# A change to a kernel

A Trainium2 kernel in raw Bass. Each change is traced through the code before it is run; then its result is given, and at the end why.

## The inputs

From the reference program:

~~~python
kernel_name = 'mk_gnn_preln_d4_gnn_r8_104db3'
~~~

The reference program's inputs, by name, type and shape:

~~~text
x: float32 [6250, 128]
src: int32 [106250]
dst: int32 [106250]
edge_weight: float32 [106250]
L0_gnn_Wq: float32 [128, 128]
L0_gnn_bq: float32 [128]
L0_gnn_Wk: float32 [128, 128]
L0_gnn_bk: float32 [128]
L0_gnn_Wv: float32 [128, 128]
L0_gnn_bv: float32 [128]
L0_gnn_Ws: float32 [128, 128]
L0_gnn_bs: float32 [128]
L0_gnn_Wg: float32 [384, 1]
L0_gnn_bg: float32 [1]
L0_gnn_gamma: float32 [128]
L0_gnn_beta: float32 [128]
L0_gnn_alpha: float32 []
L1_gnn_mlp_w1: float32 [256, 64]
L1_gnn_mlp_b1: float32 [64]
L1_gnn_mlp_w2: float32 [64, 1]
L1_gnn_mlp_b2: float32 [1]
L1_gnn_conv_w: float32 [128, 128]
L1_gnn_conv_b: float32 [128]
L2_gnn_W1: float32 [128, 128]
L2_gnn_b1: float32 [128]
L2_gnn_W2: float32 [128, 128]
L2_gnn_b2: float32 [128]
L3_gnn_W: float32 [4, 128, 32]
L3_gnn_a_l: float32 [4, 32, 1]
L3_gnn_a_r: float32 [4, 32, 1]
L3_gnn_bias: float32 [128]
~~~

## The kernel

This version passes the check below. Parts that the changes do not touch are left out, as marked.

~~~python
import concourse.bass as bass
from concourse import mybir
from contextlib import ExitStack
fp32 = mybir.dt.float32
bf16 = mybir.dt.bfloat16
i32 = mybir.dt.int32
ALU = mybir.AluOpType
ACT = mybir.ActivationFunctionType
AX = mybir.AxisListType.X
P = 128
N = 6250
E = 106250
# ... lines 13 to 18 left out
TB = 8
# ... lines 20 to 23 left out
ROWS = NPAD + P
GB = 7
GROUPS = NB // GB
DVE_TILES = 2
# ... lines 28 to 49 left out
def gnn_kernel(nc, a, out):
# ... lines 51 to 70 left out
    with ctx:
        x_nat = sb("x_nat", [P, NB, F])
        keep = sb("keep", [P, NB, F])
        acc = sb("acc", [P, 2, ROWS])
# ... lines 75 to 207 left out
        def score_pass(layer):
# ... lines 209 to 211 left out
            with Phase(nc) as cx:
# ... lines 213 to 223 left out
                s_hot = sem(cx, L + "s_hot")
# ... lines 225 to 228 left out
                if layer == 1:
# ... lines 230 to 236 left out
                    dlo, dhi = acc[:, 0, 0:T], acc[:, 1, 0:T]
# ... lines 238 to 260 left out
                with nc.Block() as block:
# ... lines 262 to 303 left out
                    def _(pe):
                        def turn(n, b):
                            pe.wait_ge(s_hot, n + 1)
# ... lines 307 to 367 left out
                    def _(dve):
# ... lines 369 to 381 left out
                        onehot(hot[:, 0], 0).then_inc(s_hot, 1)
                        def meet(n, b, i):
                            rb = rows[:, b * TB:(b + 1) * TB, :]
                            dve.wait_ge(s_tr, n + 1)
                            onehot(hot[:, 1 - b], n + 1).then_inc(s_hot, 1)
# ... lines 387 to 455 left out
        def softmax(layer):
            scale, eps = (SCALE, 0.0) if layer == 0 else (1.0, 1e-8)
            with Phase(nc) as cx:
                L = f"x{layer}_"
                dchunk = sb(L + "dchunk", [P, CE + 2], i32, cx)
                room = acc[:].rearrange("p k n -> p (k n)")
# ... lines 462 to 499 left out
                        for j in range(CT):
                            last = nc.tensor.transpose(pB[:, j, :], by_chunk[:, j], ident[:])
                        last.then_inc(s_turn, 1)
                        pe.wait_ge(s_whole, 1)
                        for k in range(2):
                            last = nc.tensor.matmul(pR[0:1, k * P:(k + 1) * P], whole[:, k:k + 1], ident[:],
                                                    start=True, stop=True)
                        last.then_inc(s_rowg, 1)
                        for k, (buf, at) in enumerate(ends):
                            pe.wait_ge(s_end, k + 1)
                            nc.tensor.matmul(pR[0:1, 2 * P:3 * P], buf[:, at:at + 1], ident[:], start=True, stop=True
                                             ).then_inc(s_row, 1)
                            pe.wait_ge(s_car, k + 1)
                            o = k % 2
                            nc.tensor.matmul(pR[:, 3 * P:3 * P + 1], carry[0:1, k, o:o + P], one[0:1, :],
                                             start=True, stop=True).then_inc(s_init, 1)
                        pe.wait_ge(s_w, 1)
                        for j in range(CT):
                            last = nc.tensor.transpose(pB[:, j, :], lg[:, j * P:(j + 1) * P], ident[:])
                        last.then_inc(s_back, 1)
                    @block.scalar
                    def _(act_e):
                        act_e.wait_ge(s_turn, 1)
                        for j in range(0, CT, 4):
                            m = min(4, CT - j)
                            last = nc.scalar.activation(lg[:, j * P:(j + m) * P].rearrange("p (j e) -> p j e", e=P),
                                                        pB[:, j:j + m, :], ACT.Copy)
                        last.then_inc(s_lg, 1)
                        act_e.wait_ge(s_diff, 1)
                        nc.scalar.activation(lg[:], lg[:], ACT.Exp, scale=scale).then_inc(s_exp, 1)
                        act_e.wait_ge(s_back, 1)
                        for j in range(0, CT, 4):
                            m = min(4, CT - j)
                            nc.scalar.activation(by_chunk[:, j:j + m], pB[:, j:j + m, :], ACT.Copy)
                    @block.vector
                    def _(dve):
                        c = Chain(dve, s_c)
                        dve.wait_ge(s_dc, 16 * H)
                        c.link(nc.vector.tensor_tensor(same, dchunk[:, 0:CE + 1], dchunk[:, 1:CE + 2], ALU.is_equal))
                        nc.vector.tensor_reduce(whole[:, 0:1], same[:, 0:CE], AX, ALU.min)
                        nc.vector.tensor_reduce(whole[:, 1:2], same[:, 1:CE + 1], AX, ALU.min).then_inc(s_whole, 1)
                        nc.vector.tensor_scalar(brk, same, 1.0, BIG, ALU.subtract, ALU.mult)
                        nc.vector.memset(carry[:], -BIG)
                        dve.wait_ge(s_rowg, 1)
                        c.link(nc.vector.tensor_copy(rowg[:].rearrange("p k n -> p (k n)"), pR[0:1, 0:2 * P]))
                        c.link(nc.vector.tensor_scalar(rowp[:], rowg[:], 1.0, BIG, ALU.subtract, ALU.mult))
                        c.link(nc.vector.memset(carry[:, 2, :], 0.0))
                        def segment_scan(k, out, data, marks, rows_, op0, op1, start):
                            back = k % 2
                            m = marks[:, 1:CE + 1] if back else marks[:, 0:CE]
                            rev = (lambda ap: ap[:, ::-1]) if back else (lambda ap: ap)
                            nc.vector.tensor_tensor_scan(rev(out), rev(m), rev(data), start, op0, op1
                                                         ).then_inc(s_end, 1)
                            dve.wait_ge(s_row, k + 1)
                            row = pR[0:1, 2 * P:3 * P]
                            to = carry[:, k, 0:P] if back else carry[:, k, 1:P + 1]
                            nc.vector.tensor_tensor_scan(rev(to), rev(rows_[:, back, :]), rev(row), start, op0, op1
                                                         ).then_inc(s_car, 1)
                            dve.wait_ge(s_init, k + 1)
                            c.link(nc.vector.tensor_copy(init[:, k:k + 1], pR[:, 3 * P:3 * P + 1]))
                            c.link(nc.vector.tensor_tensor_scan(rev(out), rev(m), rev(data), init[:, k:k + 1],
                                                                op0, op1))
                        dve.wait_ge(s_lg, 1)
                        segment_scan(0, fw, lg[:], brk, rowp, ALU.add, ALU.max, -BIG)
                        segment_scan(1, bw[:], fw, brk, rowp, ALU.add, ALU.max, -BIG)
                        nc.vector.tensor_tensor(lg[:], lg[:], bw[:], ALU.subtract).then_inc(s_diff, 1)
                        dve.wait_ge(s_exp, 1)
                        segment_scan(2, fw, lg[:], same, rowg, ALU.mult, ALU.add, 0.0)
                        segment_scan(3, bw[:], fw, brk, rowp, ALU.add, ALU.max, -BIG)
                        if eps:
                            c.link(nc.vector.tensor_scalar(bw[:], bw[:], eps, None, ALU.add))
                        c.link(nc.vector.reciprocal(bw[:], bw[:]))
                        nc.vector.tensor_tensor(lg[:], lg[:], bw[:], ALU.mult).then_inc(s_w, 1)
        def aggregate(name, weights):
            gather = weights is None
            with Phase(nc) as cx:
                L = name + "_"
                hot = sb(L + "hot", [P, 2, TB, P], fp32, cx)
                rows = sb(L + "rows", [P, 2 * TB, F], fp32, cx)
                wrow = rows if gather else sb(L + "wrow", [P, 2 * TB, F], fp32, cx)
# ... lines 580 to 586 stand in the diff
                s_sum = sem(cx, L + "s_sum")
                s_free = s_sum if gather else s_wrow
                s_add = sem(cx, L + "s_add")
                if weights == "edge":
                    line = sb(L + "line", [P, 2, TB * P], fp32, cx)
                    hot_lo = sb(L + "hot_lo", [P, 2, TB * P], bf16, cx)
                    hot_hi = sb(L + "hot_hi", [P, 2, TB, NB], fp32, cx)
                    hi_i = sb(L + "hi_i", [P, T], i32, cx)
                    hi_f = score[:, T:2 * T]
                    wedge = sb(L + "wedge", [P, 2, TB], fp32, cx)
                    pS = ps(cx, L + "pS", [P, 2, TB, F // 2])[:, :, :, 0:NB]
                    s_line = [sem(cx, L + f"s_line{b}") for b in range(2)]
                    s_dist = sem(cx, L + "s_dist")
                    s_lo = sem(cx, L + "s_lo")
                    s_look = sem(cx, L + "s_look")
                    part = sb(L + "part", [P, 3, NB], bf16, cx)
                    rest = sb(L + "rest", [P, 2, NB], fp32, cx)
                    s_split = sem(cx, L + "s_split")
                    s_hi = sem(cx, L + "s_hi")
                    s_pick = sem(cx, L + "s_pick")
                    s_picked = sem(cx, L + "s_picked")
                    s_wedge = sem(cx, L + "s_wedge")
                def weigh(n, b):
                    half = slice(b * TB, (b + 1) * TB)
                    if weights == "head":
                        return nc.gpsimd.tensor_tensor(wrow[:, half, :].rearrange("p t (h d) -> p t h d", d=D),
                                                       rows[:, half, :].rearrange("p t (h d) -> p t h d", d=D),
                                                       of_batch(n).unsqueeze(3).to_broadcast([P, TB, H, D]), ALU.mult)
                    return nc.gpsimd.tensor_tensor(wrow[:, half, :], rows[:, half, :],
                                                   wedge[:, b].unsqueeze(2).to_broadcast([P, TB, F]), ALU.mult)
                with nc.Block() as block:
                    @block.gpsimd
                    def _(pool):
                        pool.sem_inc(s_wrow, 2)
                        if not gather:
                            with pool.Fori(0, ROUNDS) as i:
                                for b in range(2):
                                    if weights == "edge":
                                        pool.wait_ge(s_wedge, i * 2 + b + 1)
                                    pool.wait_ge(s_sum, i * 2 + b + 1)
                                    pool.wait_ge(s_rows[b], 16)
                                    pool.wait_ge(s_rows[b], i * 16 + 16)
                                    weigh(i * 2 + b, b).then_inc(s_wrow, 1)
                        if gather:
                            for n in range(BATCHES):
                                b = n % 2
                                pool.wait_ge(s_free, n + 1)
                                for u in range(TB):
                                    t = n * TB + u
                                    nc.gpsimd.indirect_dma_start(
                                        rows[:, b * TB + u, :], None, tab_row,
                                        bass.IndirectOffsetOnAxis(src_idx[:, t:t + 1], 0)).then_inc(s_rows[b], 16)
                    @block.sync
                    def _(sp):
                        if not gather:
                            with sp.Fori(0, ROUNDS) as i:
                                for b in range(2):
                                    sp.wait_ge(s_free, i * 2 + b + 1)
                                    sp.dma_start(rows[:, b * TB:(b + 1) * TB, :],
                                                 spill[:, bass.ds((i * 2 + b) * TB, TB), :]).then_inc(s_rows[b], 16)
                    @block.tensor
                    def _(pe):
                        def look_up(n, b):
                            pe.wait_ge(s_lo, n + 1)
                            pe.wait_ge(s_picked, n + 1)
                            for u in range(TB):
                                for k in range(3):
                                    last = nc.tensor.matmul(pS[:, b, u, :], hot_lo[:, b, u * P:(u + 1) * P],
# ... lines 655 to 665 stand in the diff
                                                        start=True, stop=True)
                            last.then_inc(s_sum, 1)
                        if weights == "edge":
                            pe.sem_inc(s_picked, 2)
                            pe.wait_ge(s_split, 7)
                            look_up(0, 0)
                            with pe.Fori(0, ROUNDS - 1) as i:
                                look_up(i * 2 + 1, 1)
                                sum_up(i * 2, 0, i)
                                look_up(i * 2 + 2, 0)
                                sum_up(i * 2 + 1, 1, i)
                            look_up(BATCHES - 1, 1)
                            sum_up(BATCHES - 2, 0, ROUNDS - 1)
                            sum_up(BATCHES - 1, 1, ROUNDS - 1)
                        else:
                            with pe.Fori(0, ROUNDS) as i:
                                for b in range(2):
                                    sum_up(i * 2 + b, b, i)
                    @block.scalar
                    def _(act_e):
                        def hot_part(n, b):
                            act_e.wait_ge(s_sum, n + 1)
                            for u in range(by_dve, TB):
                                last = nc.scalar.activation(hot[:, b, u, :], iota[:], ACT.Square, scale=-1.0,
                                                            bias=local[:, bass.ds(n * TB + u, 1)])
                            last.then_inc(s_square, 1)
# ... lines 692 to 698 stand in the diff
                        if weights == "edge":
                            def load_line(n, b):
                                nc.scalar.dma_start(line[:, b, :], bass.AP(
                                    tensor=src_lo.tensor, offset=n * (TB * P), ap=[[0, P], [1, TB * P]])
                                ).then_inc(s_line[b], 16)
                            def hot_low(n, b, i, more):
                                act_e.wait_ge(s_line[b], i * 16 + 16)
                                act_e.wait_ge(s_look, n + 1)
                                nc.scalar.activation(hot_lo[:, b], line[:, b], ACT.Square, bias=minus_p[:]
                                                     ).then_inc(s_dist, 1)
                                act_e.wait_ge(s_dist, n + 1)
                                nc.scalar.activation(hot_lo[:, b], hot_lo[:, b], ACT.Relu, scale=-1.0, bias=one[:]
                                                     ).then_inc(s_lo, 1)
                                if more:
                                    load_line(n + 2, b)
                                hot_part(n, b)
                            act_e.sem_inc(s_look, 2)
                            for b in range(2):
                                load_line(b, b)
                            with act_e.Fori(0, ROUNDS - 1) as i:
                                for b in range(2):
                                    hot_low(i * 2 + b, b, i, True)
                            for b in range(2):
                                hot_low(BATCHES - 2 + b, b, ROUNDS - 1, False)
                    @block.vector
# ... lines 724 to 729 stand in the diff
                                nc.vector.tensor_tensor(
                                    hot_hi[:, b], iota[:, 0:NB].unsqueeze(1).to_broadcast([P, TB, NB]),
                                    hi_f[:, bass.ds(n * TB, TB)].unsqueeze(2).to_broadcast([P, TB, NB]),
                                    ALU.is_equal).then_inc(s_hi, 1)
                                dve.wait_ge(s_look, n + 3)
                                dve.wait_ge(s_hi, n + 1)
                                nc.vector.tensor_tensor(hot_hi[:, b], hot_hi[:, b], pS[:, b], ALU.mult
                                                        ).then_inc(s_pick, 1)
                                dve.wait_ge(s_pick, n + 1)
                                dve.wait_ge(s_wrow, n + 1)
                                nc.vector.tensor_reduce(wedge[:, b], hot_hi[:, b], AX, ALU.add).then_inc(s_picked, 1)
                                dve.wait_ge(s_picked, n + 3)
                                nc.vector.tensor_tensor(wedge[:, b], wedge[:, b], score[:, bass.ds(n * TB, TB)],
                                                        ALU.mult).then_inc(s_wedge, 1)
                        def add_windows(n, b):
                            dve.load(regs, base[0:1, bass.ds(n * TB, TB)])
                            dve.wait_ge(s_sum, n + 3)
                            for u in range(TB):
                                at = dve.snap(regs[u], min_val=0, max_val=N)
                                dve.wait_ge(s_add, n * TB + u + 1)
                                nc.vector.tensor_tensor(acc[:, u % 2, bass.ds(at, P)], acc[:, u % 2, bass.ds(at, P)],
                                                        pA[:, b, u, :], ALU.add).then_inc(s_add, 1)
                        dve.sem_inc(s_sum, 2)
                        if weights == "edge":
                            c = Chain(dve, s_split)
                            c.link(nc.vector.tensor_copy(part[:, 0, :], dinv[:, 0:NB]))
                            c.link(nc.vector.tensor_tensor(rest[:, 0, :], dinv[:, 0:NB], part[:, 0, :], ALU.subtract))
                            c.link(nc.vector.tensor_copy(part[:, 1, :], rest[:, 0, :]))
                            c.link(nc.vector.tensor_tensor(rest[:, 1, :], rest[:, 0, :], part[:, 1, :], ALU.subtract))
                            c.link(nc.vector.tensor_copy(part[:, 2, :], rest[:, 1, :]))
                            c.link(nc.vector.tensor_scalar(hi_i[:], src_idx[:], 7, None, ALU.logical_shift_right))
                            c.link(nc.vector.tensor_copy(hi_f, hi_i[:]))
                        nc.vector.memset(acc[:], 0.0).then_inc(s_add, 2)
                        prepare(0, 0)
                        with dve.Fori(0, ROUNDS - 1) as i:
                            prepare(i * 2 + 1, 1)
                            add_windows(i * 2, 0)
                            prepare(i * 2 + 2, 0)
                            add_windows(i * 2 + 1, 1)
                        prepare(BATCHES - 1, 1)
                        add_windows(BATCHES - 2, 0)
                        add_windows(BATCHES - 1, 1)
        def node_phase(kind):
            cols = w_of[kind].shape[1] if kind in w_of else 0
            sums = kind != "in"
            own = {"gcn": keep, "mid": keep, "gat": keep, "out": x_nat}.get(kind)
            norms = {"gate": 2, "mid": 0, "out": 0}.get(kind, 1)
            slabbed = kind in ("in", "gate", "gat")
            SW = {"in": 3 * F, "gate": 2 * F, "gat": F + 2 * H}.get(kind, 1)
            RING = 4
            with Phase(nc) as cx:
                L = kind + "_"
                xin = sb(L + "xin", [P, 2, GB, F], fp32, cx)
                hb = sb(L + "hb", [P, 2, GB, F], fp32, cx)
                tmp = sb(L + "tmp", [P, GB, F], fp32, cx)
                tm2 = sb(L + "tm2", [P, GB, F], fp32, cx)
                gskip = sb(L + "gskip", [P, 2, GB, F], fp32, cx) if kind == "gate" else None
                accs = sb(L + "accs", [P, 2, GB * P], fp32, cx)
                hT = sb(L + "hT", [P, GB * P], fp32, cx)
                stats = sb(L + "stats", [P, GB, 6], fp32, cx)
                mv = sb(L + "mv", [P, GB, 2], fp32, cx)
                rss = sb(L + "rss", [P, 2, 2, GB], fp32, cx)
                nbs = sb(L + "nbs", [P, 2, 2, GB], fp32, cx)
                spacer = sb(L + "spacer", [P, 1], fp32, cx)
                z = sb(L + "z", [P, 2, GB], fp32, cx)
                slab = sb(L + "slab", [P, 2, GB, SW], fp32, cx)
                pA = ps(cx, L + "pA", [P, 8, P])
                pH = ps(cx, L + "pH", [P, 8, P])
                pG = ps(cx, L + "pG", [P, RING, 4 * F])
                s_c = sem(cx, L + "s_c")
                s_stage = sem(cx, L + "s_stage")
                s_sums = sem(cx, L + "s_sums")
                s_read = sem(cx, L + "s_read")
                s_var = sem(cx, L + "s_var")
                s_std = sem(cx, L + "s_std")
                s_nb = sem(cx, L + "s_nb")
                s_n1 = sem(cx, L + "s_n1")
                s_z = sem(cx, L + "s_z")
                s_gate = sem(cx, L + "s_gate")
                s_skip = sem(cx, L + "s_skip")
                s_h = sem(cx, L + "s_h")
                s_ht = sem(cx, L + "s_ht")
                s_hT = sem(cx, L + "s_hT")
                s_mm = sem(cx, L + "s_mm")
                s_ev = sem(cx, L + "s_ev")
                s_st = [sem(cx, L + f"s_st{b}") for b in range(2)]
                s_x = sem(cx, L + "s_x")
                def rows_of(table, g, c0, c1):
                    return table[0:NPAD, c0:c1].rearrange("(b p) c -> p b c", p=P)[:, bass.ds(g * GB, GB), :]
                stores = {"in": [(tab_qv, 0, 2 * F, 0), (tab_k, 0, F, 2 * F)],
                          "gate": [(tab_ax, 0, F // 2 + F, 0), (tab_b, 0, F // 2, F // 2 + F)],
                          "gcn": [(tab_row, 0, F, 0)], "mid": [(tab_row, 0, F, 0)],
                          "gat": [(tab_wh, 0, F + H, 0), (tab_er, 0, H, F + H)], "out": []}[kind]
                def groups(eng, body):
                    with eng.Fori(0, (GROUPS - 3) // 2) as i:
                        for b in range(2):
                            body(i * 2 + b, b, i)
                    for g in range(GROUPS - 3, GROUPS):
                        body(g, g % 2, g // 2)
                def there(g, n=0):
                    return not isinstance(g, int) or g + n < GROUPS
                assert GROUPS % 2 == 1
                with nc.Block() as block:
                    @block.sync
                    def _(sp):
                        sp.sem_inc(s_st[0], 16)
                        sp.sem_inc(s_st[1], 16)
                        sp.sem_inc(s_ht, 2)
                        sp.sem_inc(s_hT, 1)
                        sp.sem_inc(s_mm, GB)
                        sp.sem_inc(s_sums, 1)
                        sp.sem_inc(s_read, 1)
                        sp.sem_inc(s_ev, RING)
                        def store(g, b, i):
                            if kind == "out":
                                sp.wait_ge(s_x, g + 1)
# ... lines 846 to 874 left out
                    def _(ae):
                        def stage(g):
                            if sums:
                                ae.wait_ge(s_sums, g + 1)
                                nc.scalar.activation(accs[:], acc[:, :, bass.ds(g * (GB * P), GB * P)], ACT.Copy
# ... lines 880 to 1060 left out
        aggregate("sum0", "head")
# ... lines 1062 to 1064 left out
        aggregate("sum1", "edge")
# ... lines 1066 to 1072 left out
        aggregate("sum4", "head")
# ... lines 1074 to 1105 left out
~~~

## The check

Each version is built for the chip and then run in the instruction-level simulator with its race detector on. The run must end, and the outputs must be finite and agree with the reference within bounds. A version can fail by a data race, a semaphore race, a deadlock, NaN or inf, wrong values, a read of memory that it has not written, or a refusal by the build. The simulator fills memory that was never written with NaN and refuses most reads of bytes that still belong to an earlier tile. The race detector takes semaphore waits and drains, with what follows from them, as order. Queue order serves between TensorE's matmuls and transposes, except in the row-tile case below; on another engine it does not order a compute instruction's write after an earlier compute instruction's read, whatever the distance. It also counts as data races, when nothing orders them, two engines on one PSUM bank and 32-partition quadrant, reads included; two matmuls from different row tiles of one tiling mode into one bank and quadrant; and two Pool instructions in which different Q7 cores both read or both write the same 16 partitions, the cores being counted from each operand's start partition. A wait on an engine's compute instruction covers its earlier compute instructions. Most reads of SBUF or PSUM bytes last written under another tensor's name are refused, padding included.

## Change 1, to the kernel above

~~~diff
--- before.py
+++ after.py
@@ -580,7 +580,7 @@
                 pA = ps(cx, L + "pA", [P, 2, TB, P])
                 s_rows = [sem(cx, L + f"s_rows{b}") for b in range(2)]
                 s_hot = sem(cx, L + "s_hot")
-                by_dve = TB if gather else DVE_TILES
+                by_dve = 0 if gather else DVE_TILES
                 s_square = sem(cx, L + "s_square")
                 s_hot_act = sem(cx, L + "s_hot_act")
                 s_wrow = sem(cx, L + "s_wrow")
@@ -655,11 +655,11 @@
                                                             part[:, k, :], start=k == 0, stop=k == 2)
                             last.then_inc(s_look, 1)
                         def sum_up(n, b, i):
-                            pe.wait_ge(s_hot, n + 1)
+                            pe.wait_ge(s_hot_act, n + 1)
                             if gather:
                                 pe.wait_ge(s_rows[b], i * (16 * TB) + 16 * TB)
                             else:
-                                pe.wait_ge(s_hot_act, n + 1)
+                                pe.wait_ge(s_hot, n + 1)
                                 pe.wait_ge(s_wrow, n + 3)
                             for u in range(TB):
                                 last = nc.tensor.matmul(pA[:, b, u, :], wrow[:, b * TB + u, :], hot[:, b, u, :],
@@ -692,7 +692,7 @@
                             act_e.wait_ge(s_square, n + 1)
                             nc.scalar.activation(hot[:, b, by_dve:TB, :], hot[:, b, by_dve:TB, :], ACT.Relu,
                                                  scale=-1.0, bias=one[:]).then_inc(s_hot_act, 1)
-                        if weights == "head":
+                        if weights != "edge":
                             with act_e.Fori(0, ROUNDS) as i:
                                 for b in range(2):
                                     hot_part(i * 2 + b, b)
@@ -724,6 +724,8 @@
                     def _(dve):
                         regs = [dve.alloc_register(L + f"at{u}") for u in range(TB)]
                         def prepare(n, b):
+                            if gather:
+                                return
                             dve.wait_ge(s_sum, n + 1)
                             onehot(hot[:, b, 0:by_dve, :], n, by_dve).then_inc(s_hot, 1)
                             if weights == "edge":
~~~

### Trace

1. Hunks in order.
 - `by_dve = 0 if gather else DVE_TILES`: in gather phases the DVE builds 0 of the 8 tiles of `hot`, and ACT slices become `0:TB`.
 - `sum_up`: every kind now waits `s_hot_act` n+1 first; gather drops `s_hot`; non-gather takes `s_hot` second.
 - `if weights != "edge":` makes ACT run `hot_part` for gather too.
 - `prepare` returns at once in gather, so its `s_sum` wait and its `s_hot` increment vanish there.

2. Non-gather kinds. "head" and "edge" keep `by_dve = 2`, and the same three waits stand before the first matmul, in another order. `s_hot` comes from `prepare`, `s_hot_act` from `hot_part`, `s_wrow` from `weigh`. None of these producers waits for a PE instruction that lies behind the swapped wait, so "sum0", "sum1" and "sum4" behave as before. The gather calls themselves stand in left-out lines; `gather = weights is None` and its branches show that the kind exists.

3. Does ACT build a legal `hot` in gather? `range(by_dve, TB)` is 0..7. Each Square reads `iota` and `local[:, n*8+u]`, the operands used in "head", and the last one increments `s_square`. The Relu waits `s_square >= n+1`, reads `hot[:, b, 0:8]` and writes it back: (iota - local)^2 becomes max(0, 1 - d^2), which is 1 on a match and 0 at other integers. All 8 tiles are written before the Relu reads them. No uninitialised byte arises here.

4. Can ACT start, and does it respect PE's reads of `hot`? `dve.sem_inc(s_sum, 2)` still runs. Batch 0 needs 1 and batch 1 needs 2, both met at once. Batch 2 needs `s_sum >= 3`, that is 2 plus the increment of `sum_up(0)`; its matmuls have then finished reading `hot[:, 0]`. Last batch BATCHES-1 needs BATCHES, met by `sum_up(BATCHES-3)`. PE's first increment follows `s_hot_act >= 1`, which follows ACT's wait on the DVE's 2, so the increments are ordered. `hot` is closed by the `s_sum` wait in `hot_part`.

5. Rows. Pool waits `s_free`, equal to `s_sum`, at n+1, then issues 8 gathers raising `s_rows[b]` by 128. PE waits i*128 + 128, the full count for that buffer. Batch 2 refills half 0 only after `sum_up(0)`. Since Pool cannot issue batch 2 before PE has waited out batch 0, the counts do not mix.

6. What went with the removed DVE work? `s_hot` was also the only wait in gather's `sum_up` on a DVE instruction. Before, the DVE order was `prepare(0)`, `prepare(1)`, `add_windows(0)`, `prepare(2)`, `add_windows(1)`. PE's wait `s_hot >= 3` ahead of `sum_up(2)` was met by `onehot` of batch 2, which sits after `add_windows(0)` on the DVE, and a wait on a compute instruction covers its engine's earlier compute instructions. That protected `pA`. Does anything still do so?

7. `pA` is `[P, 2, 8, 128]` fp32: 8 KiB per partition, 4 KiB or two banks per half. `sum_up(0)` writes `pA[:, 0]`, raising `s_sum` to 3. This releases `add_windows(0)`, which waits `s_sum >= 3` and reads `pA[:, 0, u, :]` in eight chained adds. The same 3 releases ACT for batch 2 and Pool for batch 2.
 PE's `sum_up(2)` then waits `s_hot_act >= 3` (ACT, itself behind `s_sum` only) and `s_rows[0] >= 256` (Pool DMAs, behind `s_sum` only). Neither chain contains any DVE instruction after the initial `sem_inc`. `s_add` is waited only by the DVE. So the matmuls into `pA[:, 0]` are unordered with the reads by `add_windows(0)`.

8. Middle trip: `sum_up(n+2)` against `add_windows(n)` has the same gap, for each n up to BATCHES-3. In non-gather the gap is closed, since `s_hot` is still waited. The Trainium skill's PSUM page says that TensorE and VectorE on one bank and quadrant at once raise a collision error, and nothing in hardware arbitrates; the detector needs only the missing order.

9. Other places: `add_windows` keeps its own waits, `s_add` starts at 2 after the memset, and `s_wrow`'s `sem_inc` by 2 has no waiter in gather. No cycle appears: ACT and Pool advance through `s_sum`, and PE through `s_hot_act` and `s_rows`, with the DVE behind.

10. Weighing: `hot`, `rows` and the counts hold; the unguarded reuse of `pA` is present in the ordering graph on every schedule, starting at batch 2. Wrong sums could follow from it, but the race should be reported first. The forecast is a data race on `pA` in the first gather phase.

Verdict before the run: it fails with a data race (chance of passing: 4 in 100).

### Result

The version failed with a data race.

~~~text
PsumBankConflict: PSUM bank conflict (core 0): PE WRITE(sum2_pA) and the earlier DVE READ(sum2_pA) both use PSUM bank 0, partitions 0-31, and nothing orders them: the earlier instruction is DVE instruction #4436 and engine PE is only synchronized with DVE instructions through #4431.
Prior Instruction I-14468 : DVE TensorTensor out=[dt.float32@acc_set:R[DVE_tmp_14473][[12800, 128], [1, 128]]] in=[dt.float32@acc_set:R[DVE_tmp_14473][[12800, 128], [1, 128]], dt.float32@sum2_pA_set+384:[[2048, 128], [1, 128]]] op=AluOpType.add  update:S[sum2_s_add]++1
Current Instruction I-14255 :  PE Matmult wait:S[sum2_s_rows0]>=R[PE_tmp_14252] out=[dt.float32@sum2_pA_set:[[2048, 128], [1, 128]]] in=[dt.float32@sum2_hot_set:[[2048, 128], [1, 128]], dt.float32@sum2_rows_set:[[2048, 128], [1, 128]]] start_tensor_calc=True stop_tensor_calc=True tile_size=(128, 128) tile_position=(0, 0) 
~~~

## Trying a fix

Steps 6 and 7 found it: PE's write of `sum2_pA`, bank 0, meets an `add_windows` read at +384, tile 3. DVE #4436 is that read; PE is synchronized only through #4431. A repair must make `sum_up(n)` wait for `add_windows(n-2)`, counted by `s_add`.

~~~diff
--- before.py
+++ after.py
@@ -658,4 +658,5 @@
                             pe.wait_ge(s_hot_act, n + 1)
                             if gather:
+                                pe.wait_ge(s_add, n * TB + 2)
                                 pe.wait_ge(s_rows[b], i * (16 * TB) + 16 * TB)
                             else:
@@ -749,8 +750,9 @@
                             for u in range(TB):
                                 at = dve.snap(regs[u], min_val=0, max_val=N)
-                                dve.wait_ge(s_add, n * TB + u + 1)
+                                dve.wait_ge(s_add, n * TB + u + TB + 1)
                                 nc.vector.tensor_tensor(acc[:, u % 2, bass.ds(at, P)], acc[:, u % 2, bass.ds(at, P)],
                                                         pA[:, b, u, :], ALU.add).then_inc(s_add, 1)
                         dve.sem_inc(s_sum, 2)
+                        dve.sem_inc(s_add, TB)
                         if weights == "edge":
                             c = Chain(dve, s_split)
~~~

`s_add` starts at 8, the memset adds 2, and batches 0 to n-2 add 8 each: n*8+2, exactly PE's threshold, never negative. The DVE's own waits shift by 8, so add 0 still needs the memset. `add_windows(n-2)` needs only `sum_up(n-2)`, so no cycle appears. The remaining risk is a semaphore race between the initial increment and the memset's, though both are issued by the DVE in order, or a second hidden fault. Chance of passing: 87 in 100.

The patched version passed the check.

The run confirms, in the simulator and not on a chip, that the `s_add` wait closes the race on `pA`. It cures the fault, and ACT still builds `hot`. The wait covers a little more than the fault: it holds PE until all eight adds have read both banks of the half, and from batch 1 on also until the memset of `acc`, which the matmuls do not touch. The old `s_hot` wait gave this order too. The threshold is exact from batch 1 on: batch 0 waits 2 where 10 is reached. Nor does `add_windows(n-2)` need only `sum_up(n-2)`: `dve.wait_ge(s_add, n * TB + u + TB + 1)` also needs the memset and earlier adds.

## Why change 1 failed

The Trainium skill's PSUM page gives the deciding rule: two engines on one bank and quadrant collide, and the chip does not arbitrate. A chip would be exposed to the error and to wrong reads (not run). Before the change, `pe.wait_ge(s_hot, n + 1)` protected the reads of `pA` in `add_windows`: in `sum_up(n+2)` it waited for `onehot` of batch n+2, which follows `add_windows(n)` on the DVE.

The trace in hindsight. Steps 6, 7 and 8 decided it, and they hold: without `s_hot`, the chains that release the PE contain no DVE instruction after the first `sem_inc`. The result settles which phase, `sum2`, whose call stands in left-out lines; step 2 inferred the existence of gather phases from the `gather` branches. The patched version leaves the ACT-built `hot` of steps 3 and 4 as it was and passes, which supports their closure in the simulator.

To carry over. When a change takes a producer's work off an engine, list what the consumer's wait on that producer also covered; here the dropped `s_hot` wait had ordered the PE's reuse of a PSUM half after the DVE's earlier reads.
